# Prologue rework: direct scale broadcast, half-width condition weights, regrouped row sums and reordered start-up

A Trainium2 kernel in raw Bass, reviewed for correctness before it was run.

## The reference

~~~python
import numpy as np
import jax
import jax.numpy as jnp
def _softmax(x, axis=-1):
    return jax.nn.softmax(x, axis=axis)
def _gelu(x):
    return jax.nn.gelu(x, approximate=True)
def _silu(x):
    return jax.nn.silu(x)
def _sigmoid(x):
    return jax.nn.sigmoid(x)
def _layernorm(x, axis=-1, eps=1e-05):
    m = jnp.mean(x, axis=axis, keepdims=True)
    v = jnp.var(x, axis=axis, keepdims=True)
    return (x - m) / jnp.sqrt(v + eps)
def _scatter_add(tgt, idx, src, axis=0):
    return tgt.at[idx].add(src)
def _segment_sum(src, seg, n):
    return jax.ops.segment_sum(src, seg, n)
kernel_name = 'mk_adaln_ffn_d1_seqx_r4_6cd185'
def setup_inputs(seed: int=0):
    np.random.seed(seed)
    _w = jnp.asarray
    def _rec_inputs():
        import jax
        import jax.numpy as jnp
        _rk = jax.random.key(seed)
        x = -7.109e-05 + 0.9999 * jax.random.normal(jax.random.fold_in(_rk, 1), (64, 64, 1024), jnp.float32)
        _lenS = 64 - jax.random.randint(jax.random.fold_in(_rk, 7), (64,), 0, max(1, 64 // 4) + 1, jnp.int32)
        _lenS2 = 64 - jax.random.randint(jax.random.fold_in(_rk, 8), (64,), 0, max(1, 64 // 4) + 1, jnp.int32)
        itok_B_0_15 = jax.random.randint(jax.random.fold_in(_rk, 11), (64,), 0, 16, jnp.int32)
        return (x, itok_B_0_15)
    x, itok_B_0_15 = _rec_inputs()
    def _L0_cond_setup():
        import jax, jax.numpy as jnp
        import numpy as np
        NUM_CONDITIONS = 16
        IN_CH = 64
        OUT_CH = 64
        B = 64
        T = 1024
        key = jax.random.key(seed)
        k_x, k_w, k_c = jax.random.split(key, 3)
        x = jax.random.normal(k_x, (B, IN_CH, T), dtype=jnp.float32)
        bound = float(np.sqrt(6.0 / IN_CH))
        weights = jax.random.uniform(k_w, (NUM_CONDITIONS, IN_CH, OUT_CH), dtype=jnp.float32, minval=-bound, maxval=bound)
        condition = jax.random.randint(k_c, (B,), 0, NUM_CONDITIONS, dtype=jnp.int64)
        return {'x': x, 'weights': weights, 'condition': condition}
    _L0_cond_all = _L0_cond_setup()
    _L0_cond_in = {k: v for k, v in _L0_cond_all.items() if k in ('weights',)}
    del _L0_cond_all
    def _L0_ffn_setup():
        import jax, jax.numpy as jnp
        import numpy as np
        IN_FEATURES = 1024
        def _dequantize(qweight, scale, zero_point):
            N, K_packed = qweight.shape
            groups = K_packed // 3
            p = qweight.reshape(N, groups, 3)
            v0 = p[:, :, 0] & 63
            v1 = p[:, :, 0] >> 6 & 63
            v2 = p[:, :, 1] & 63
            v3 = p[:, :, 2] & 63
            unpacked = jnp.stack([v0, v1, v2, v3], axis=2).reshape(N, groups * 4)
            unpacked = unpacked[:, :IN_FEATURES]
            return (unpacked.astype(jnp.float32) - zero_point) * scale
        key = jax.random.key(seed)
        k1, k2, k3, k4, k5 = jax.random.split(key, 5)
        x = jax.random.normal(k1, (8, 512, 1024), dtype=jnp.float32)
        qweight = jax.random.randint(k2, (1024, 768), 0, 1024, dtype=jnp.int32)
        weight_scale = jax.random.uniform(k3, (1024, 1), dtype=jnp.float32) * 0.02 + 0.001
        weight_zero_point = jax.random.uniform(k4, (1024, 1), dtype=jnp.float32) * 63.0
        bias = jax.random.normal(k5, (1024,), dtype=jnp.float32)
        return {'x': x, 'qweight': qweight, 'weight_scale': weight_scale, 'weight_zero_point': weight_zero_point, 'bias': bias}
    _L0_ffn_all = _L0_ffn_setup()
    _L0_ffn_in = {k: v for k, v in _L0_ffn_all.items() if k in ('qweight', 'weight_scale', 'weight_zero_point', 'bias')}
    del _L0_ffn_all
    return {'x': x, 'itok_B_0_15': itok_B_0_15, 'L0_cond_weights': _L0_cond_in['weights'], 'L0_ffn_qweight': _L0_ffn_in['qweight'], 'L0_ffn_weight_scale': _L0_ffn_in['weight_scale'], 'L0_ffn_weight_zero_point': _L0_ffn_in['weight_zero_point'], 'L0_ffn_bias': _L0_ffn_in['bias']}
def reference(x, itok_B_0_15, L0_cond_weights, L0_ffn_qweight, L0_ffn_weight_scale, L0_ffn_weight_zero_point, L0_ffn_bias):
    import jax
    import jax.numpy as jnp
    def _L0_cond_ref(x, weights, condition):
        import jax, jax.numpy as jnp
        import numpy as np
        NUM_CONDITIONS = 16
        IN_CH = 64
        OUT_CH = 64
        B = 64
        T = 1024
        W = weights[condition]
        return jnp.einsum('bct,bcd->bdt', x, W)
    def _L0_ffn_ref(x, qweight, weight_scale, weight_zero_point, bias):
        import jax, jax.numpy as jnp
        import numpy as np
        IN_FEATURES = 1024
        def _dequantize(qweight, scale, zero_point):
            N, K_packed = qweight.shape
            groups = K_packed // 3
            p = qweight.reshape(N, groups, 3)
            v0 = p[:, :, 0] & 63
            v1 = p[:, :, 0] >> 6 & 63
            v2 = p[:, :, 1] & 63
            v3 = p[:, :, 2] & 63
            unpacked = jnp.stack([v0, v1, v2, v3], axis=2).reshape(N, groups * 4)
            unpacked = unpacked[:, :IN_FEATURES]
            return (unpacked.astype(jnp.float32) - zero_point) * scale
        w = _dequantize(qweight, weight_scale, weight_zero_point)
        return jnp.einsum('bsk,nk->bsn', x, w) + bias
    x = x + _L0_ffn_ref(_L0_cond_ref(x, L0_cond_weights, itok_B_0_15), L0_ffn_qweight, L0_ffn_weight_scale, L0_ffn_weight_zero_point, L0_ffn_bias)
    return x
_drawn_inputs = setup_inputs
def setup_inputs(seed=0):
    import zlib
    import numpy as np
    out = dict(_drawn_inputs(seed))
    spreads = {}
    factors = {}
    for name, (base, spread) in spreads.items():
        noise = np.random.default_rng([zlib.crc32(name.encode()), seed]).standard_normal(out[name].shape)
        drawn = base * np.exp(spread * noise) if base else spread * noise
        out[name] = jnp.asarray(drawn.astype(out[name].dtype))
    for name, factor in factors.items():
        out[name] = (out[name] * factor).astype(out[name].dtype)
    return out
~~~

## The kernel before

This version passed the check below.

~~~python
from contextlib import ExitStack
import concourse.bass as bass
from concourse import mybir
ALU = mybir.AluOpType
ACT = mybir.ActivationFunctionType
F32 = mybir.dt.float32
F32R = mybir.dt.float32r
BF16 = mybir.dt.bfloat16
I32 = mybir.dt.int32
I16 = mybir.dt.int16
P = 128
WARMUP = 9
QCENTER = 32.0
QMASK = 63
QBITS = 6
def adaln_ffn(nc: bass.Bass, x, cond, weights, qweight, scale, zero, bias, out):
    B, C, K = x.shape
    NCOND, _, S = weights.shape
    N, KP = qweight.shape
    assert C == S == P // 2 and N == K
    G = KP // 3
    KT = K // P
    NT = N // P
    H = 2
    NH = N // H
    TILES = B // 2
    RING = 4
    LEAD = 2
    PAIRS = [(j, j + 1) for j in range(0, RING, 2)]
    LOADLEAD = LEAD + RING
    TRIPS = TILES // RING
    assert TILES % RING == 0
    x_rows = x.rearrange("b c k -> (b c) k")
    out_rows = out.rearrange("b s n -> (b s) n")
    with ExitStack() as ctx:
        def sb(name, shape, dt):
            return ctx.enter_context(nc.sbuf_tensor(name, shape, dt))
        def psum(name, shape, dt):
            return ctx.enter_context(nc.psum_tensor(name, shape, dt))
        def sem(name):
            return ctx.enter_context(nc.semaphore(name))
        ids = sb("ids", [1, B], I32)
        x_sb = sb("x_sb", [P, RING, K], F32)
        w_sb = sb("w_sb", [P, RING, P], F32)
        y_hi = sb("y_hi", [P, RING, KT, P], F32R)
        y_lo = sb("y_lo", [P, RING, KT, P], F32R)
        qT = sb("qT", [P, KT, N], F32R)
        q_raw = sb("q_raw", [P, NT, KP], I32)
        q_int = sb("q_int", [P, 4, G, 4], I16)
        ident = sb("ident", [P, P], BF16)
        scale_row = sb("scale_row", [1, N], F32)
        ones = sb("ones", [1, P], F32)
        scale_bc = sb("scale_bc", [P, N], F32)
        bias_bc = sb("bias_bc", [P, N], F32)
        zs_bc = sb("zs_bc", [P, N], F32)
        xsum = sb("xsum", [P, RING], F32)
        ysum = sb("ysum", [P, RING], F32)
        warm = sb("warm", [P, 512], BF16)
        junk = sb("junk", [P, 2, K], BF16)
        resid = sb("resid", [P, RING, N], F32)
        o_sb = sb("o_sb", [P, 2, N], F32)
        y_ps = psum("y_ps", [P, 2, 2, KT, S], F32)
        o_ps = psum("o_ps", [P, H, NH], F32)
        ysum_ps = psum("ysum_ps", [P, 512], F32)
        qt_ps = psum("qt_ps", [P, KT, P], BF16)
        ysum_banks = [ysum_ps[:, :], qt_ps[:, :, :].bitcast(F32).rearrange("p t n -> p (t n)")]
        qt_banks = [qt_ps[:, :, :], o_ps[:, 1, :].bitcast(BF16).rearrange("p (t n) -> p t n", t=KT)]
        last_pieces = [(o_ps[:, 1, 0:NH // 2], NH, NH // 2),
                       (y_ps[:, 0, 0, :, :].rearrange("p t r -> p (t r)")[:, 0:NH // 2], NH + NH // 2, NH // 2)]
        ids_loaded = sem("ids_loaded")
        x_loaded = [sem(f"x_loaded{s}") for s in range(RING)]
        w_loaded = [sem(f"w_loaded{s}") for s in range(RING)]
        q_loaded = [sem(f"q_loaded{n}") for n in range(NT)]
        scale_loaded = sem("scale_loaded")
        zero_loaded = sem("zero_loaded")
        bias_loaded = sem("bias_loaded")
        w_zeroed = sem("w_zeroed")
        blank_ready = sem("blank_ready")
        ident_ready = sem("ident_ready")
        ones_ready = sem("ones_ready")
        scale_ps_ready = sem("scale_ps_ready")
        scale_ready = sem("scale_ready")
        zs_ready = sem("zs_ready")
        q_part = sem("q_part")
        qt_ps_ready = sem("qt_ps_ready")
        qt_ready = sem("qt_ready")
        warm_ready = sem("warm_ready")
        y_ps_ready = sem("y_ps_ready")
        y_hi_ready = sem("y_hi_ready")
        y_lo_ready = sem("y_lo_ready")
        xsum_ready = sem("xsum_ready")
        ysum_ps_ready = sem("ysum_ps_ready")
        ysum_ready = sem("ysum_ready")
        xbias_ready = sem("xbias_ready")
        resid_ready = sem("resid_ready")
        o_ps_ready = [sem(f"o_ps_ready{h}") for h in range(H)]
        scaled = [sem(f"scaled{h}") for h in range(H)]
        o_ready = [sem(f"o_ready{h}") for h in range(H)]
        o_stored = [[sem(f"o_stored{h}_{s}") for s in range(2)] for h in range(H)]
        block = ctx.enter_context(nc.Block())
        def x_arrived(eng, j, i):
            eng.wait_ge(x_loaded[j % RING], (i + j // RING + 1) * 16)
        def load_q(eng, n):
            eng.dma_start(q_raw[:, n, :], qweight[n * P:(n + 1) * P, :]).then_inc(q_loaded[n], 16)
        @block.sync
        def _(sp):
            def load_x(j, i):
                t = i * RING + j
                sp.dma_start(x_sb[:, j % RING, :],
                             x_rows[bass.ds(t * P, P), :]).then_inc(x_loaded[j % RING], 16)
            def load_w(j, i):
                t = i * RING + j
                picked = [sp.value_load(ids[0:1, bass.ds(t * 2 + half, 1)], min_val=0, max_val=NCOND - 1)
                          for half in range(2)]
                for half in range(2):
                    rows = slice(half * S, (half + 1) * S)
                    sp.dma_start(w_sb[rows, j % RING, rows],
                                 weights[bass.ds(picked[half], 1), :, :].rearrange("a c s -> (a c) s")
                                 ).then_inc(w_loaded[j % RING], 16)
            def reload(j, i):
                old = i * RING + j - RING + 1
                sp.wait_ge(y_ps_ready, old * 2)
                sp.wait_ge(ysum_ps_ready, old * 2)
                sp.wait_ge(xsum_ready, old)
                sp.wait_ge(xbias_ready, old)
                load_x(j, i)
                load_w(j, i)
            def store(j, i, h):
                t = i * RING + j
                sp.wait_ge(o_ready[h], t + 1)
                sp.dma_start(out_rows[bass.ds(t * P, P), h * NH:(h + 1) * NH],
                             o_sb[:, j % 2, h * NH:(h + 1) * NH]).then_inc(o_stored[h][j % 2], 16)
            def store_last():
                t = TILES - 1
                store(t % RING, t // RING, 0)
                for n, (_, col, width) in enumerate(last_pieces):
                    sp.wait_ge(o_ready[1], t + 1 + n)
                    sp.dma_start(out_rows[t * P:(t + 1) * P, col:col + width],
                                 o_sb[:, t % 2, col:col + width]).then_inc(o_stored[1][t % 2], 16)
            sp.dma_start(ids[:], cond.rearrange("(a b) -> a b", a=1)).then_inc(ids_loaded, 16)
            load_x(0, 0)
            sp.dma_start(scale_row[:], scale.rearrange("n a -> a n")).then_inc(scale_loaded, 16)
            sp.wait_ge(ids_loaded, 16)
            sp.wait_ge(w_zeroed, 1)
            load_w(0, 0)
            load_q(sp, 3)
            load_x(1, 0)
            load_w(1, 0)
            for n in range(4, NT):
                load_q(sp, n)
            sp.dma_start(bias_bc[:], bias.partition_broadcast(P)).then_inc(bias_loaded, 16)
            sp.dma_start(zs_bc[:], zero.rearrange("n a -> (n a)").partition_broadcast(P)).then_inc(zero_loaded, 16)
            load_x(2, 0)
            load_w(2, 0)
            load_x(3, 0)
            load_w(3, 0)
            reload(4, 0)
            reload(5, 0)
            store(0, 0, 0)
            reload(6, 0)
            store(0, 0, 1)
            store(1, 0, 0)
            reload(7, 0)
            store(2, 0, 0)
            store(1, 0, 1)
            reload(8, 0)
            store(2, 0, 1)
            reload(9, 0)
            def step(pair, i, loads=True):
                if loads:
                    for j in pair:
                        reload(j + LOADLEAD, i)
                for j in pair:
                    for h in range(H):
                        store(j, i, h)
            for h in range(H):
                store(3, 0, h)
            with sp.Fori(1, TRIPS - 2) as i:
                for pair in PAIRS:
                    step(pair, i)
            step(PAIRS[0], TRIPS - 2)
            step(PAIRS[1], TRIPS - 2, loads=False)
            step(PAIRS[0], TRIPS - 1, loads=False)
            for h in range(H):
                store(2, TRIPS - 1, h)
            store_last()
            for h in range(H):
                for s in range(2):
                    stores = TILES // 2 + (len(last_pieces) - 1) * (h == 1 and s == (TILES - 1) % 2)
                    sp.wait_ge(o_stored[h][s], 16 * stores)
        @block.tensor
        def _(pe):
            def wait_mix(j, i):
                t = i * RING + j
                x_arrived(pe, j, i)
                pe.wait_ge(w_loaded[j % RING], (i + j // RING + 1) * 32)
                if not isinstance(t, int) or t >= 2:
                    pe.wait_ge(y_lo_ready, (t - 1) * 2)
            def mix(j, i):
                slot = j % RING
                Q = P // 2
                for kt in range(KT):
                    for part in range(2):
                        for half in range(2):
                            rows = slice(half * C, (half + 1) * C)
                            k0 = kt * P + part * Q
                            last = nc.tensor.matmul(y_ps[part * Q:(part + 1) * Q, j % 2, half, kt, :],
                                                    x_sb[rows, slot, k0:k0 + Q], w_sb[rows, slot, rows],
                                                    start=True, stop=True)
                            if kt == KT - 1 and part == 1:
                                last.then_inc(y_ps_ready, 1)
            def sum_y(j, i):
                t = i * RING + j
                slot = j % RING
                pe.wait_ge(w_loaded[slot], (i + j // RING + 1) * 32)
                pe.wait_ge(xsum_ready, t + 1)
                if not isinstance(t, int) or t >= 1:
                    pe.wait_ge(ysum_ready, t)
                nc.tensor.matmul(ysum_ps[:, slot:slot + 1], w_sb[:, slot, :], xsum[:, slot:slot + 1],
                                 start=True, stop=True).then_inc(ysum_ps_ready, 2)
            q_cols = q_int[:, :, :, :].rearrange("p n g j -> p n (g j)").bitcast(BF16)
            def transpose_q(n):
                pe.wait_ge(q_part, 3 * (n + 1))
                if n >= 2:
                    pe.wait_ge(qt_ready, n - 1)
                for kt in range(KT):
                    last = nc.tensor.transpose(qt_banks[n % 2][:, kt, :], q_cols[:, n % 4, kt * P:(kt + 1) * P],
                                               ident[:])
                last.then_inc(qt_ps_ready, 1)
            def wait_linear(j, i, h):
                t = i * RING + j
                if h == 0:
                    pe.wait_ge(y_lo_ready, t * 2 + 2)
                if not isinstance(t, int) or t >= 1:
                    pe.wait_ge(scaled[h], t)
            def linear(j, i, h):
                wait_linear(j, i, h)
                products(o_ps[:, h, :], h * NH, NH, j % RING).then_inc(o_ps_ready[h], 1)
            def products(bank, col, width, slot, kts=range(KT), parts=(y_hi, y_lo)):
                for kt in kts:
                    for part in parts:
                        last = nc.tensor.matmul(bank, part[:, slot, kt, :], qT[:, kt, col:col + width],
                                                start=(kt == 0 and part is y_hi),
                                                stop=(kt == KT - 1 and part is y_lo))
                return last
            def wait_pair(pair, i):
                for j in pair:
                    wait_mix(j + LEAD, i)
                    pe.wait_ge(xsum_ready, i * RING + j + LEAD + 1)
                pe.wait_ge(ysum_ready, i * RING + pair[0] + LEAD)
            def sum_y_halves(j):
                slot = j % RING
                for half in range(2):
                    rows = slice(half * C, (half + 1) * C)
                    last = nc.tensor.matmul(ysum_banks[half][rows, slot:slot + 1], w_sb[rows, slot, rows],
                                            xsum[rows, slot:slot + 1], start=True, stop=True)
                    last.then_inc(ysum_ps_ready, 1)
            def step(pair, i, mixes=True, ahead=True):
                if mixes:
                    for j in pair:
                        sum_y_halves(j + LEAD)
                    for j in pair:
                        mix(j + LEAD, i)
                a, b = pair
                for h in range(H):
                    linear(a, i, h)
                linear(b, i, 0)
                pe.wait_ge(scaled[1], i * RING + b)
                products(o_ps[:, 1, :], NH, NH, b % RING, range(KT - 1))
                if ahead:
                    wait_pair((a + LEAD, b + LEAD), i)
                products(o_ps[:, 1, :], NH, NH, b % RING, range(KT - 1, KT)).then_inc(o_ps_ready[1], 1)
            def keep_warm(times):
                for _ in range(times):
                    nc.tensor.matmul(ysum_ps[:], warm[:, 0:P], warm[:], start=True, stop=True)
            def spread_scale(h):
                pe.wait_ge(scale_loaded, 16)
                if h:
                    pe.wait_ge(scale_ready, h)
                nc.tensor.matmul(ysum_ps[:], ones[:], scale_row[:, h * NH:(h + 1) * NH],
                                 start=True, stop=True).then_inc(scale_ps_ready, 1)
            def left_half(kts):
                return products(o_ps[:, 0, :], 0, NH, 1, kts)
            pe.wait_ge(warm_ready, 1)
            keep_warm(WARMUP)
            pe.wait_ge(ident_ready, 1)
            transpose_q(0)
            keep_warm(2)
            transpose_q(1)
            wait_mix(0, 0)
            mix(0, 0)
            pe.wait_ge(ones_ready, 1)
            spread_scale(0)
            transpose_q(2)
            pe.wait_ge(qt_ready, 2)
            pe.wait_ge(y_hi_ready, 2)
            products(o_ps[:, 0, 0:2 * P], 0, 2 * P, 0, parts=(y_hi,))
            wait_linear(0, 0, 0)
            products(o_ps[:, 0, 0:2 * P], 0, 2 * P, 0, parts=(y_lo,))
            transpose_q(3)
            wait_mix(1, 0)
            mix(1, 0)
            transpose_q(4)
            pe.wait_ge(qt_ready, 4)
            products(o_ps[:, 0, 2 * P:NH], 2 * P, NH - 2 * P, 0).then_inc(o_ps_ready[0], 1)
            spread_scale(1)
            wait_linear(1, 0, 0)
            left_half(range(0, 3))
            transpose_q(5)
            pe.wait_ge(scale_ready, 2)
            sum_y(0, 0)
            left_half(range(3, 6))
            transpose_q(6)
            left_half(range(6, KT)).then_inc(o_ps_ready[0], 1)
            sum_y(1, 0)
            transpose_q(7)
            wait_mix(2, 0)
            mix(2, 0)
            pe.wait_ge(qt_ready, NT)
            linear(0, 0, 1)
            sum_y(2, 0)
            linear(2, 0, 0)
            wait_mix(3, 0)
            mix(3, 0)
            sum_y(3, 0)
            linear(1, 0, 1)
            wait_mix(4, 0)
            mix(4, 0)
            sum_y(4, 0)
            linear(2, 0, 1)
            wait_mix(5, 0)
            mix(5, 0)
            sum_y(5, 0)
            linear(3, 0, 0)
            pe.wait_ge(scaled[1], 3)
            products(o_ps[:, 1, :], NH, NH, 3, range(KT - 1))
            wait_pair(PAIRS[0], 1)
            products(o_ps[:, 1, :], NH, NH, 3, range(KT - 1, KT)).then_inc(o_ps_ready[1], 1)
            with pe.Fori(1, TRIPS - 1) as i:
                for pair in PAIRS:
                    step(pair, i)
            step(PAIRS[0], TRIPS - 1, ahead=False)
            for h in range(H):
                linear(RING - 2, TRIPS - 1, h)
            linear(RING - 1, TRIPS - 1, 0)
            pe.wait_ge(scaled[1], TILES - 1)
            for bank, col, width in last_pieces:
                products(bank, col, width, RING - 1).then_inc(o_ps_ready[1], 1)
        @block.scalar
        def _(act):
            def sum_x(j, i):
                x_arrived(act, j, i)
                if not isinstance(i, int) or i * RING + j >= RING:
                    act.wait_ge(ysum_ps_ready, (i * RING + j - RING + 1) * 2)
                nc.scalar.activation(junk[:, j % 2, :], x_sb[:, j % RING, :], ACT.Copy,
                                     accum_out=xsum[:, j % RING:j % RING + 1]).then_inc(xsum_ready, 1)
            def high(j, i):
                t = i * RING + j
                for half in range(2):
                    act.wait_ge(y_ps_ready, t * 2 + half + 1)
                    cols = slice(half * S, (half + 1) * S)
                    nc.scalar.activation(y_hi[:, j % RING, :, cols], y_ps[:, j % 2, half, :, :],
                                         ACT.Copy).then_inc(y_hi_ready, 1)
            def copy_ysum(j, i):
                t = i * RING + j
                act.wait_ge(ysum_ps_ready, (t + 1) * 2)
                if not isinstance(t, int) or t >= RING:
                    act.wait_ge(resid_ready, t - RING + 1)
                slot = j % RING
                nc.scalar.activation(ysum[:, slot:slot + 1], ysum_ps[:, slot:slot + 1],
                                     ACT.Copy, scale=-1.0).then_inc(ysum_ready, 1)
            def copy_ysum_halves(j, i):
                t = i * RING + j
                slot = j % RING
                act.wait_ge(resid_ready, t - RING + 1)
                for half in range(2):
                    rows = slice(half * C, (half + 1) * C)
                    act.wait_ge(ysum_ps_ready, t * 2 + half + 1)
                    last = nc.scalar.activation(ysum[rows, slot:slot + 1], ysum_banks[half][rows, slot:slot + 1],
                                                ACT.Copy, scale=-1.0)
                last.then_inc(ysum_ready, 1)
            def place_q(n):
                act.wait_ge(qt_ps_ready, n + 1)
                nc.scalar.activation(qT[:, :, n * P:(n + 1) * P], qt_banks[n % 2].bitcast(I16), ACT.Copy,
                                     bias=-QCENTER).then_inc(qt_ready, 1)
            for n in range(3):
                load_q(act, n)
            place_q(0)
            place_q(1)
            high(0, 0)
            place_q(2)
            sum_x(0, 0)
            place_q(3)
            high(1, 0)
            place_q(4)
            sum_x(1, 0)
            place_q(5)
            copy_ysum(0, 0)
            place_q(6)
            sum_x(2, 0)
            place_q(7)
            copy_ysum(1, 0)
            high(2, 0)
            copy_ysum(2, 0)
            sum_x(3, 0)
            high(3, 0)
            copy_ysum(3, 0)
            sum_x(4, 0)
            def step(pair, i, sums=True):
                for j in pair:
                    high(j + LEAD, i)
                for j in pair:
                    copy_ysum_halves(j + LEAD, i)
                if sums:
                    for j in pair:
                        sum_x(j + 2 * LEAD, i)
            high(4, 0)
            copy_ysum(4, 0)
            sum_x(5, 0)
            high(5, 0)
            copy_ysum(5, 0)
            for t in range(6, 8):
                sum_x(t, 0)
            with act.Fori(1, TRIPS - 1) as i:
                for pair in PAIRS:
                    step(pair, i)
            step(PAIRS[0], TRIPS - 1, sums=False)
        @block.vector
        def _(dve):
            def unpack_q(n):
                dve.wait_ge(q_loaded[n], 16)
                words = q_raw[:, n, :].bitcast(I16).rearrange("p (g w e) -> p g w e", w=3, e=2)
                to = q_int[:, n % 4, :, :]
                if n >= 4:
                    dve.wait_ge(qt_ps_ready, n - 3)
                nc.vector.tensor_scalar(to[:, :, 0], words[:, :, 0, 0], QMASK, None,
                                        ALU.bitwise_and).then_inc(q_part, 1)
                nc.vector.tensor_scalar(to[:, :, 1], words[:, :, 0, 0], QBITS, QMASK,
                                        ALU.logical_shift_right, ALU.bitwise_and).then_inc(q_part, 1)
                nc.vector.tensor_scalar(to[:, :, 2:4], words[:, :, 1:3, 0], QMASK, None,
                                        ALU.bitwise_and).then_inc(q_part, 1)
            def low(j, i):
                t = i * RING + j
                for half in range(2):
                    dve.wait_ge(y_hi_ready, t * 2 + half + 1)
                    cols = slice(half * S, (half + 1) * S)
                    nc.vector.tensor_tensor(y_lo[:, j % RING, :, cols], y_ps[:, j % 2, half, :, :],
                                            y_hi[:, j % RING, :, cols].bitcast(F32),
                                            ALU.subtract).then_inc(y_lo_ready, 1)
            def residual(j, i):
                t = i * RING + j
                dve.wait_ge(xbias_ready, t + 1)
                dve.wait_ge(ysum_ready, t + 1)
                nc.vector.scalar_tensor_tensor(resid[:, j % RING, :], zs_bc[:], ysum[:, j % RING:j % RING + 1],
                                               resid[:, j % RING, :], ALU.mult, ALU.add).then_inc(resid_ready, 1)
            def scale_out(j, i, h):
                t = i * RING + j
                cols = slice(h * NH, (h + 1) * NH)
                dve.wait_ge(o_ps_ready[h], t + 1)
                if not isinstance(i, int):
                    dve.wait_ge(o_stored[h][j % 2], (i * (RING // 2) + j // 2) * 16)
                elif t >= 2:
                    dve.wait_ge(o_stored[h][j % 2], t // 2 * 16)
                nc.vector.tensor_tensor(o_sb[:, j % 2, cols], o_ps[:, h, :], scale_bc[:, cols],
                                        ALU.mult).then_inc(scaled[h], 1)
            def add_residual(j, i, h):
                t = i * RING + j
                cols = slice(h * NH, (h + 1) * NH)
                dve.wait_ge(scaled[h], t + 1)
                dve.wait_ge(resid_ready, t + 1)
                nc.vector.tensor_tensor(o_sb[:, j % 2, cols], o_sb[:, j % 2, cols],
                                        resid[:, j % RING, cols], ALU.add).then_inc(o_ready[h], 1)
            def finish(j, i, h):
                scale_out(j, i, h)
                add_residual(j, i, h)
            def place_scale(h):
                dve.wait_ge(scale_ps_ready, h + 1)
                nc.vector.tensor_copy(scale_bc[:, h * NH:(h + 1) * NH], ysum_ps[:]).then_inc(scale_ready, 1)
            nc.vector.memset(warm[:], 0.0).then_inc(warm_ready, 1)
            nc.vector.memset(ones[:], 1.0).then_inc(ones_ready, 1)
            for n in range(3):
                unpack_q(n)
            low(0, 0)
            unpack_q(3)
            place_scale(0)
            unpack_q(4)
            unpack_q(5)
            low(1, 0)
            dve.wait_ge(scale_ready, 1)
            scale_out(0, 0, 0)
            place_scale(1)
            unpack_q(6)
            unpack_q(7)
            dve.wait_ge(zero_loaded, 16)
            dve.wait_ge(scale_ready, 2)
            nc.vector.scalar_tensor_tensor(zs_bc[:], zs_bc[:], QCENTER, scale_bc[:],
                                           ALU.subtract, ALU.mult).then_inc(zs_ready, 1)
            scale_out(1, 0, 0)
            dve.wait_ge(zs_ready, 1)
            residual(0, 0)
            low(2, 0)
            add_residual(0, 0, 0)
            finish(0, 0, 1)
            residual(1, 0)
            add_residual(1, 0, 0)
            scale_out(2, 0, 0)
            low(3, 0)
            scale_out(1, 0, 1)
            residual(2, 0)
            add_residual(2, 0, 0)
            add_residual(1, 0, 1)
            low(4, 0)
            finish(2, 0, 1)
            low(5, 0)
            residual(3, 0)
            for h in range(H):
                finish(3, 0, h)
            def step(pair, i, lows=True):
                if lows:
                    for j in pair:
                        low(j + LEAD, i)
                for j in pair:
                    residual(j, i)
                    for h in range(H):
                        finish(j, i, h)
            with dve.Fori(1, TRIPS - 1) as i:
                for pair in PAIRS:
                    step(pair, i)
            step(PAIRS[0], TRIPS - 1)
            residual(2, TRIPS - 1)
            for h in range(H):
                finish(2, TRIPS - 1, h)
            residual(RING - 1, TRIPS - 1)
            finish(RING - 1, TRIPS - 1, 0)
            t = TILES - 1
            dve.wait_ge(o_stored[1][t % 2], t // 2 * 16)
            for n, (bank, col, width) in enumerate(last_pieces):
                cols = slice(col, col + width)
                dve.wait_ge(o_ps_ready[1], t + 1 + n)
                nc.vector.tensor_tensor(o_sb[:, t % 2, cols], bank, scale_bc[:, cols], ALU.mult).then_inc(scaled[1], 1)
                dve.wait_ge(scaled[1], t + 1 + n)
                nc.vector.tensor_tensor(o_sb[:, t % 2, cols], o_sb[:, t % 2, cols], resid[:, t % RING, cols],
                                        ALU.add).then_inc(o_ready[1], 1)
        @block.gpsimd
        def _(pool):
            nc.gpsimd.memset(w_sb[:], 0.0).then_inc(w_zeroed, 1)
            nc.gpsimd.memset(ident[:], 0.0).then_inc(blank_ready, 1)
            pool.wait_ge(blank_ready, 1)
            nc.gpsimd.affine_select(out=ident[:], in_=ident[:], compare_op=ALU.not_equal, fill=1.0, base=0,
                                    pattern=[[-1, P]], channel_multiplier=1).then_inc(ident_ready, 1)
            pool.wait_ge(bias_loaded, 16)
            pool.wait_ge(q_part, 3 * NT)
            def add_bias(j, i):
                x_arrived(pool, j, i)
                if not isinstance(i, int) or i * RING + j >= RING:
                    for h in range(H):
                        pool.wait_ge(o_ready[h], i * RING + j - RING + 1)
                nc.gpsimd.tensor_tensor(resid[:, j % RING, :], x_sb[:, j % RING, :], bias_bc[:],
                                        ALU.add).then_inc(xbias_ready, 1)
            for j in range(RING):
                add_bias(j, 0)
            with pool.Fori(1, TRIPS) as i:
                for j in range(RING):
                    add_bias(j, i)
_INS = ['x', 'itok_B_0_15', 'L0_cond_weights', 'L0_ffn_qweight', 'L0_ffn_weight_scale',
        'L0_ffn_weight_zero_point', 'L0_ffn_bias']
def kernel(**inputs):
    import numpy as _np
    import concourse.bacc as _bacc
    from concourse import mybir as _mybir
    from concourse.bass_utils import run_bass_kernel_spmd as _run
    nc = _bacc.Bacc("TRN2", target_bir_lowering=False, num_devices=1)
    arrays, args = {}, []
    for name in _INS:
        a = _np.ascontiguousarray(inputs[name])
        arrays[f"in_{name}_dram"] = a
        args.append(nc.dram_tensor(f"in_{name}_dram", a.shape, _mybir.dt.from_np(a.dtype), kind="ExternalInput").ap())
    args.append(nc.dram_tensor("out_0_dram", inputs["x"].shape, _mybir.dt.float32, kind="ExternalOutput").ap())
    adaln_ffn(nc, *args)
    r = _run(nc, [arrays], core_ids=[0])
    return r.results[0]["out_0_dram"]
~~~

## The change

The change shortens the start-up. It drops the zero-padded block-diagonal weight buffer and the matmul that spread the scale row, and loads scale, bias and zero point as broadcast rows from the Activation queue. One row-sum routine now serves both the prologue and the loop; it alternates output partitions so that neighbouring tiles land in different quadrants. The first tile's left half is finished in two column pieces. Mixes and row sums of the first six tiles are grouped so that TensorE switches work less often.

~~~diff
--- before.py
+++ after.py
@@ -40,17 +40,15 @@
         def sem(name):
             return ctx.enter_context(nc.semaphore(name))
         ids = sb("ids", [1, B], I32)
         x_sb = sb("x_sb", [P, RING, K], F32)
-        w_sb = sb("w_sb", [P, RING, P], F32)
+        w_sb = sb("w_sb", [P, RING, S], F32)
         y_hi = sb("y_hi", [P, RING, KT, P], F32R)
         y_lo = sb("y_lo", [P, RING, KT, P], F32R)
         qT = sb("qT", [P, KT, N], F32R)
         q_raw = sb("q_raw", [P, NT, KP], I32)
         q_int = sb("q_int", [P, 4, G, 4], I16)
         ident = sb("ident", [P, P], BF16)
-        scale_row = sb("scale_row", [1, N], F32)
-        ones = sb("ones", [1, P], F32)
         scale_bc = sb("scale_bc", [P, N], F32)
         bias_bc = sb("bias_bc", [P, N], F32)
         zs_bc = sb("zs_bc", [P, N], F32)
         xsum = sb("xsum", [P, RING], F32)
@@ -73,14 +71,11 @@
         q_loaded = [sem(f"q_loaded{n}") for n in range(NT)]
         scale_loaded = sem("scale_loaded")
         zero_loaded = sem("zero_loaded")
         bias_loaded = sem("bias_loaded")
-        w_zeroed = sem("w_zeroed")
         blank_ready = sem("blank_ready")
         ident_ready = sem("ident_ready")
-        ones_ready = sem("ones_ready")
-        scale_ps_ready = sem("scale_ps_ready")
-        scale_ready = sem("scale_ready")
+        left_scaled = sem("left_scaled")
         zs_ready = sem("zs_ready")
         q_part = sem("q_part")
         qt_ps_ready = sem("qt_ps_ready")
         qt_ready = sem("qt_ready")
@@ -101,8 +96,10 @@
         def x_arrived(eng, j, i):
             eng.wait_ge(x_loaded[j % RING], (i + j // RING + 1) * 16)
         def load_q(eng, n):
             eng.dma_start(q_raw[:, n, :], qweight[n * P:(n + 1) * P, :]).then_inc(q_loaded[n], 16)
+        def load_row(eng, dst, src, s):
+            eng.dma_start(dst[:], src.partition_broadcast(P)).then_inc(s, 16)
         @block.sync
         def _(sp):
             def load_x(j, i):
                 t = i * RING + j
@@ -113,9 +110,9 @@
                 picked = [sp.value_load(ids[0:1, bass.ds(t * 2 + half, 1)], min_val=0, max_val=NCOND - 1)
                           for half in range(2)]
                 for half in range(2):
                     rows = slice(half * S, (half + 1) * S)
-                    sp.dma_start(w_sb[rows, j % RING, rows],
+                    sp.dma_start(w_sb[rows, j % RING, :],
                                  weights[bass.ds(picked[half], 1), :, :].rearrange("a c s -> (a c) s")
                                  ).then_inc(w_loaded[j % RING], 16)
             def reload(j, i):
                 old = i * RING + j - RING + 1
@@ -138,35 +135,29 @@
                     sp.dma_start(out_rows[t * P:(t + 1) * P, col:col + width],
                                  o_sb[:, t % 2, col:col + width]).then_inc(o_stored[1][t % 2], 16)
             sp.dma_start(ids[:], cond.rearrange("(a b) -> a b", a=1)).then_inc(ids_loaded, 16)
             load_x(0, 0)
-            sp.dma_start(scale_row[:], scale.rearrange("n a -> a n")).then_inc(scale_loaded, 16)
             sp.wait_ge(ids_loaded, 16)
-            sp.wait_ge(w_zeroed, 1)
             load_w(0, 0)
-            load_q(sp, 3)
             load_x(1, 0)
             load_w(1, 0)
             for n in range(4, NT):
                 load_q(sp, n)
-            sp.dma_start(bias_bc[:], bias.partition_broadcast(P)).then_inc(bias_loaded, 16)
-            sp.dma_start(zs_bc[:], zero.rearrange("n a -> (n a)").partition_broadcast(P)).then_inc(zero_loaded, 16)
-            load_x(2, 0)
-            load_w(2, 0)
-            load_x(3, 0)
-            load_w(3, 0)
+            for j in range(2, RING):
+                load_x(j, 0)
+                load_w(j, 0)
             reload(4, 0)
             reload(5, 0)
             store(0, 0, 0)
-            reload(6, 0)
             store(0, 0, 1)
             store(1, 0, 0)
+            store(1, 0, 1)
+            reload(6, 0)
             reload(7, 0)
             store(2, 0, 0)
-            store(1, 0, 1)
             reload(8, 0)
+            reload(9, 0)
             store(2, 0, 1)
-            reload(9, 0)
             def step(pair, i, loads=True):
                 if loads:
                     for j in pair:
                         reload(j + LOADLEAD, i)
@@ -204,21 +195,12 @@
                         for half in range(2):
                             rows = slice(half * C, (half + 1) * C)
                             k0 = kt * P + part * Q
                             last = nc.tensor.matmul(y_ps[part * Q:(part + 1) * Q, j % 2, half, kt, :],
-                                                    x_sb[rows, slot, k0:k0 + Q], w_sb[rows, slot, rows],
+                                                    x_sb[rows, slot, k0:k0 + Q], w_sb[rows, slot, :],
                                                     start=True, stop=True)
                             if kt == KT - 1 and part == 1:
                                 last.then_inc(y_ps_ready, 1)
-            def sum_y(j, i):
-                t = i * RING + j
-                slot = j % RING
-                pe.wait_ge(w_loaded[slot], (i + j // RING + 1) * 32)
-                pe.wait_ge(xsum_ready, t + 1)
-                if not isinstance(t, int) or t >= 1:
-                    pe.wait_ge(ysum_ready, t)
-                nc.tensor.matmul(ysum_ps[:, slot:slot + 1], w_sb[:, slot, :], xsum[:, slot:slot + 1],
-                                 start=True, stop=True).then_inc(ysum_ps_ready, 2)
             q_cols = q_int[:, :, :, :].rearrange("p n g j -> p n (g j)").bitcast(BF16)
             def transpose_q(n):
                 pe.wait_ge(q_part, 3 * (n + 1))
                 if n >= 2:
@@ -247,19 +229,19 @@
                 for j in pair:
                     wait_mix(j + LEAD, i)
                     pe.wait_ge(xsum_ready, i * RING + j + LEAD + 1)
                 pe.wait_ge(ysum_ready, i * RING + pair[0] + LEAD)
-            def sum_y_halves(j):
+            def sum_y(j):
                 slot = j % RING
                 for half in range(2):
                     rows = slice(half * C, (half + 1) * C)
-                    last = nc.tensor.matmul(ysum_banks[half][rows, slot:slot + 1], w_sb[rows, slot, rows],
-                                            xsum[rows, slot:slot + 1], start=True, stop=True)
-                    last.then_inc(ysum_ps_ready, 1)
+                    place = (half + j) % 2
+                    nc.tensor.matmul(ysum_banks[half][place * S:(place + 1) * S, slot:slot + 1], w_sb[rows, slot, :],
+                                     xsum[rows, slot:slot + 1], start=True, stop=True).then_inc(ysum_ps_ready, 1)
             def step(pair, i, mixes=True, ahead=True):
                 if mixes:
                     for j in pair:
-                        sum_y_halves(j + LEAD)
+                        sum_y(j + LEAD)
                     for j in pair:
                         mix(j + LEAD, i)
                 a, b = pair
                 for h in range(H):
@@ -272,14 +254,8 @@
                 products(o_ps[:, 1, :], NH, NH, b % RING, range(KT - 1, KT)).then_inc(o_ps_ready[1], 1)
             def keep_warm(times):
                 for _ in range(times):
                     nc.tensor.matmul(ysum_ps[:], warm[:, 0:P], warm[:], start=True, stop=True)
-            def spread_scale(h):
-                pe.wait_ge(scale_loaded, 16)
-                if h:
-                    pe.wait_ge(scale_ready, h)
-                nc.tensor.matmul(ysum_ps[:], ones[:], scale_row[:, h * NH:(h + 1) * NH],
-                                 start=True, stop=True).then_inc(scale_ps_ready, 1)
             def left_half(kts):
                 return products(o_ps[:, 0, :], 0, NH, 1, kts)
             pe.wait_ge(warm_ready, 1)
             keep_warm(WARMUP)
@@ -288,50 +264,48 @@
             keep_warm(2)
             transpose_q(1)
             wait_mix(0, 0)
             mix(0, 0)
-            pe.wait_ge(ones_ready, 1)
-            spread_scale(0)
             transpose_q(2)
+            transpose_q(3)
             pe.wait_ge(qt_ready, 2)
             pe.wait_ge(y_hi_ready, 2)
             products(o_ps[:, 0, 0:2 * P], 0, 2 * P, 0, parts=(y_hi,))
             wait_linear(0, 0, 0)
-            products(o_ps[:, 0, 0:2 * P], 0, 2 * P, 0, parts=(y_lo,))
-            transpose_q(3)
+            products(o_ps[:, 0, 0:2 * P], 0, 2 * P, 0, parts=(y_lo,)).then_inc(o_ps_ready[0], 1)
             wait_mix(1, 0)
             mix(1, 0)
+            pe.wait_ge(qt_ready, 4)
+            pe.wait_ge(left_scaled, 1)
+            products(o_ps[:, 0, 2 * P:NH], 2 * P, NH - 2 * P, 0).then_inc(o_ps_ready[0], 1)
             transpose_q(4)
-            pe.wait_ge(qt_ready, 4)
-            products(o_ps[:, 0, 2 * P:NH], 2 * P, NH - 2 * P, 0).then_inc(o_ps_ready[0], 1)
-            spread_scale(1)
+            transpose_q(5)
             wait_linear(1, 0, 0)
-            left_half(range(0, 3))
-            transpose_q(5)
-            pe.wait_ge(scale_ready, 2)
-            sum_y(0, 0)
-            left_half(range(3, 6))
+            left_half(range(0, KT // 2))
             transpose_q(6)
-            left_half(range(6, KT)).then_inc(o_ps_ready[0], 1)
-            sum_y(1, 0)
+            left_half(range(KT // 2, KT)).then_inc(o_ps_ready[0], 1)
             transpose_q(7)
-            wait_mix(2, 0)
-            mix(2, 0)
+            for j in (2, 3):
+                wait_mix(j, 0)
+            pe.wait_ge(qt_ready, 7)
+            pe.wait_ge(xsum_ready, 2)
+            for j in (0, 1):
+                sum_y(j)
+            for j in (2, 3):
+                mix(j, 0)
             pe.wait_ge(qt_ready, NT)
             linear(0, 0, 1)
-            sum_y(2, 0)
             linear(2, 0, 0)
-            wait_mix(3, 0)
-            mix(3, 0)
-            sum_y(3, 0)
             linear(1, 0, 1)
-            wait_mix(4, 0)
-            mix(4, 0)
-            sum_y(4, 0)
+            for j in (4, 5):
+                wait_mix(j, 0)
+            pe.wait_ge(xsum_ready, 6)
+            pe.wait_ge(ysum_ready, 2)
+            for j in (2, 3, 4, 5):
+                sum_y(j)
+            for j in (4, 5):
+                mix(j, 0)
             linear(2, 0, 1)
-            wait_mix(5, 0)
-            mix(5, 0)
-            sum_y(5, 0)
             linear(3, 0, 0)
             pe.wait_ge(scaled[1], 3)
             products(o_ps[:, 1, :], NH, NH, 3, range(KT - 1))
             wait_pair(PAIRS[0], 1)
@@ -351,8 +325,10 @@
             def sum_x(j, i):
                 x_arrived(act, j, i)
                 if not isinstance(i, int) or i * RING + j >= RING:
                     act.wait_ge(ysum_ps_ready, (i * RING + j - RING + 1) * 2)
+                elif j >= 2:
+                    act.wait_ge(xsum_ready, j - 1)
                 nc.scalar.activation(junk[:, j % 2, :], x_sb[:, j % RING, :], ACT.Copy,
                                      accum_out=xsum[:, j % RING:j % RING + 1]).then_inc(xsum_ready, 1)
             def high(j, i):
                 t = i * RING + j
@@ -360,66 +336,61 @@
                     act.wait_ge(y_ps_ready, t * 2 + half + 1)
                     cols = slice(half * S, (half + 1) * S)
                     nc.scalar.activation(y_hi[:, j % RING, :, cols], y_ps[:, j % 2, half, :, :],
                                          ACT.Copy).then_inc(y_hi_ready, 1)
-            def copy_ysum(j, i):
-                t = i * RING + j
-                act.wait_ge(ysum_ps_ready, (t + 1) * 2)
+            def copy_ysum(j, i, newer=0):
+                t = i * RING + j
+                slot = j % RING
                 if not isinstance(t, int) or t >= RING:
                     act.wait_ge(resid_ready, t - RING + 1)
-                slot = j % RING
-                nc.scalar.activation(ysum[:, slot:slot + 1], ysum_ps[:, slot:slot + 1],
-                                     ACT.Copy, scale=-1.0).then_inc(ysum_ready, 1)
-            def copy_ysum_halves(j, i):
-                t = i * RING + j
-                slot = j % RING
-                act.wait_ge(resid_ready, t - RING + 1)
                 for half in range(2):
                     rows = slice(half * C, (half + 1) * C)
-                    act.wait_ge(ysum_ps_ready, t * 2 + half + 1)
-                    last = nc.scalar.activation(ysum[rows, slot:slot + 1], ysum_banks[half][rows, slot:slot + 1],
+                    place = (half + j) % 2
+                    act.wait_ge(ysum_ps_ready, (t + newer + 1) * 2)
+                    last = nc.scalar.activation(ysum[rows, slot:slot + 1],
+                                                ysum_banks[half][place * S:(place + 1) * S, slot:slot + 1],
                                                 ACT.Copy, scale=-1.0)
                 last.then_inc(ysum_ready, 1)
             def place_q(n):
                 act.wait_ge(qt_ps_ready, n + 1)
                 nc.scalar.activation(qT[:, :, n * P:(n + 1) * P], qt_banks[n % 2].bitcast(I16), ACT.Copy,
                                      bias=-QCENTER).then_inc(qt_ready, 1)
-            for n in range(3):
+            for n in range(NT // 2):
                 load_q(act, n)
+            load_row(act, scale_bc, scale.rearrange("n a -> (n a)"), scale_loaded)
+            load_row(act, bias_bc, bias, bias_loaded)
+            load_row(act, zs_bc, zero.rearrange("n a -> (n a)"), zero_loaded)
+            sum_x(0, 0)
             place_q(0)
             place_q(1)
             high(0, 0)
             place_q(2)
-            sum_x(0, 0)
             place_q(3)
             high(1, 0)
+            sum_x(1, 0)
             place_q(4)
-            sum_x(1, 0)
             place_q(5)
-            copy_ysum(0, 0)
             place_q(6)
             sum_x(2, 0)
             place_q(7)
+            copy_ysum(0, 0, 1)
             copy_ysum(1, 0)
             high(2, 0)
-            copy_ysum(2, 0)
-            sum_x(3, 0)
             high(3, 0)
-            copy_ysum(3, 0)
-            sum_x(4, 0)
+            for t in range(3, 6):
+                sum_x(t, 0)
+            for t in range(2, 6):
+                copy_ysum(t, 0, 5 - t)
             def step(pair, i, sums=True):
                 for j in pair:
                     high(j + LEAD, i)
                 for j in pair:
-                    copy_ysum_halves(j + LEAD, i)
+                    copy_ysum(j + LEAD, i)
                 if sums:
                     for j in pair:
                         sum_x(j + 2 * LEAD, i)
             high(4, 0)
-            copy_ysum(4, 0)
-            sum_x(5, 0)
             high(5, 0)
-            copy_ysum(5, 0)
             for t in range(6, 8):
                 sum_x(t, 0)
             with act.Fori(1, TRIPS - 1) as i:
                 for pair in PAIRS:
@@ -455,9 +426,9 @@
                                                resid[:, j % RING, :], ALU.mult, ALU.add).then_inc(resid_ready, 1)
             def scale_out(j, i, h):
                 t = i * RING + j
                 cols = slice(h * NH, (h + 1) * NH)
-                dve.wait_ge(o_ps_ready[h], t + 1)
+                dve.wait_ge(o_ps_ready[h], t + 1 + (h == 0))
                 if not isinstance(i, int):
                     dve.wait_ge(o_stored[h][j % 2], (i * (RING // 2) + j // 2) * 16)
                 elif t >= 2:
                     dve.wait_ge(o_stored[h][j % 2], t // 2 * 16)
@@ -472,47 +443,44 @@
                                         resid[:, j % RING, cols], ALU.add).then_inc(o_ready[h], 1)
             def finish(j, i, h):
                 scale_out(j, i, h)
                 add_residual(j, i, h)
-            def place_scale(h):
-                dve.wait_ge(scale_ps_ready, h + 1)
-                nc.vector.tensor_copy(scale_bc[:, h * NH:(h + 1) * NH], ysum_ps[:]).then_inc(scale_ready, 1)
             nc.vector.memset(warm[:], 0.0).then_inc(warm_ready, 1)
-            nc.vector.memset(ones[:], 1.0).then_inc(ones_ready, 1)
-            for n in range(3):
+            for n in range(NT // 2):
                 unpack_q(n)
             low(0, 0)
-            unpack_q(3)
-            place_scale(0)
+            dve.wait_ge(scale_loaded, 16)
+            dve.wait_ge(o_ps_ready[0], 1)
+            nc.vector.tensor_tensor(o_sb[:, 0, 0:2 * P], o_ps[:, 0, 0:2 * P], scale_bc[:, 0:2 * P],
+                                    ALU.mult).then_inc(left_scaled, 1)
             unpack_q(4)
             unpack_q(5)
             low(1, 0)
-            dve.wait_ge(scale_ready, 1)
-            scale_out(0, 0, 0)
-            place_scale(1)
+            dve.wait_ge(o_ps_ready[0], 2)
+            nc.vector.tensor_tensor(o_sb[:, 0, 2 * P:NH], o_ps[:, 0, 2 * P:NH], scale_bc[:, 2 * P:NH],
+                                    ALU.mult).then_inc(scaled[0], 1)
             unpack_q(6)
             unpack_q(7)
             dve.wait_ge(zero_loaded, 16)
-            dve.wait_ge(scale_ready, 2)
             nc.vector.scalar_tensor_tensor(zs_bc[:], zs_bc[:], QCENTER, scale_bc[:],
                                            ALU.subtract, ALU.mult).then_inc(zs_ready, 1)
             scale_out(1, 0, 0)
             dve.wait_ge(zs_ready, 1)
             residual(0, 0)
             low(2, 0)
+            low(3, 0)
+            scale_out(0, 0, 1)
             add_residual(0, 0, 0)
-            finish(0, 0, 1)
+            add_residual(0, 0, 1)
             residual(1, 0)
             add_residual(1, 0, 0)
             scale_out(2, 0, 0)
-            low(3, 0)
-            scale_out(1, 0, 1)
+            finish(1, 0, 1)
             residual(2, 0)
             add_residual(2, 0, 0)
-            add_residual(1, 0, 1)
             low(4, 0)
+            low(5, 0)
             finish(2, 0, 1)
-            low(5, 0)
             residual(3, 0)
             for h in range(H):
                 finish(3, 0, h)
             def step(pair, i, lows=True):
@@ -542,9 +510,8 @@
                 nc.vector.tensor_tensor(o_sb[:, t % 2, cols], o_sb[:, t % 2, cols], resid[:, t % RING, cols],
                                         ALU.add).then_inc(o_ready[1], 1)
         @block.gpsimd
         def _(pool):
-            nc.gpsimd.memset(w_sb[:], 0.0).then_inc(w_zeroed, 1)
             nc.gpsimd.memset(ident[:], 0.0).then_inc(blank_ready, 1)
             pool.wait_ge(blank_ready, 1)
             nc.gpsimd.affine_select(out=ident[:], in_=ident[:], compare_op=ALU.not_equal, fill=1.0, base=0,
                                     pattern=[[-1, P]], channel_multiplier=1).then_inc(ident_ready, 1)
~~~

## The check

The check is the build for the chip, then a run in the instruction-level simulator with its race detector on. The run must end, and the outputs must be finite and agree with the reference within bounds. The ways it can end:

A. it passes
B. a data race: two accesses to the same memory (SBUF, PSUM or DRAM) that nothing orders, a PSUM bank conflict among them
C. a semaphore race: a wait that different increments can meet, or an increment or clear that is not ordered with a wait and can change what the wait sees
D. deadlock or hang: instructions wait on each other for ever, whether the build finds the cycle, the simulator stops, or the run times out
E. NaN or inf turns up in an output or on the way
F. wrong values: finite, but they differ from the reference by more than the check allows
G. a read of memory that was never written or still holds another tile's data, or an access out of bounds
H. the build refuses the kernel: no space, an operand or instruction that the hardware rules do not allow, or a check of the builder such as low-precision accumulation
I. the chip stops the program with an error

## The review, before the run

**PSUM row-sum banks (safe).** `sum_y` writes `ysum_banks[half]` at partitions `place * S`.
- Tiles 0 and 1 follow `pe.wait_ge(qt_ready, 7)`, so `place_q(6)` has left `qt_ps`. Transpose 7 uses the `o_ps` bank.
- `copy_ysum(0, 0, 1)` waits for 4, after both sums. Tiles 2 to 5 all wait for 12. PE starts that group only after `ysum_ready` reaches 2.
- In the loop, `high` of both tiles waits on mixes issued after both sums. `wait_pair` waits for all older copies.
- `place` uses the same parity on both sides, so values return to the right `ysum` rows. The copy shifts partitions between 0 and 64, both quadrant starts.

**First output tile (safe).** `o_ps_ready[0]` gets one extra increment, matched by `t + 1 + (h == 0)`. The right-hand products wait on `left_scaled`, so VectorE is out of that bank. The left write of `o_sb` is ordered before `add_residual` through `left_scaled`, PE and `o_ps_ready[0] >= 2`. Tile 1 waits for 3 and tile 2 for 4, as PE produces them.

**Deadlock (none found).**
- PE needs `xsum_ready >= 6` before sums 2 to 5. ACT's `sum_x(5)` itself waits only for `ysum_ps_ready >= 4` and x5, and the `high(2)` and `high(3)` ahead of it need mixes 2 and 3, which PE issues before that wait.
- x5 comes from `reload(5, 0)`, which needs `ysum_ps_ready >= 4` and `xbias_ready >= 2`. Both are available by then.
- `reload(6, 0)` needs sum 2, which needs x4 and x5, already issued.
- Copies 4 and 5 need `resid_ready` 1 and 2, which VectorE produces earlier.
- All stores and reloads 4 to 9 are still present.

**Weights and rows (safe).** Only diagonal blocks of `w_sb` are read now, and each half is filled by DMA before the 32 count, so the memset is not needed. `scale_bc`, `bias_bc` and `zs_bc` each have their own semaphore, and their readers wait on it.

**Other reuse (safe).** `xsum` slots are rewritten after `ysum_ps_ready`. `y_hi` and `y_lo` slots 0 and 1 are rewritten after mixes 4 and 5, which PE issues behind the linears of tiles 0 and 1. `y_ps` is covered by `y_lo_ready`.

**Least trusted: `junk` in `sum_x`.** ACT writes `junk[:, j % 2, :]`, so tile t rewrites the slot of tile t-2. The old prologue put a `copy_ysum` between them, and that copy's wait proved the older sum complete. The new code replaces that with `act.wait_ge(xsum_ready, j - 1)`, but only in the `elif` branch, so only for tiles 2 and 3.

Tile 4 takes the first branch and waits for `ysum_ps_ready >= 2`.
- PE issued sums 0 and 1 after `xsum_ready >= 2`, which covers `sum_x(0)` and `sum_x(1)`, not `sum_x(2)`.
- Waits in between do not help. The copies wait for 4, from the same PE group.
- `high(3)` waits for mix 3. PE had then seen only `qt_ready` 7, from before `sum_x(2)`.
- `sum_x(3)` waits for 2. The x4 load was issued after `xsum_ready >= 1`.
- So nothing orders `sum_x(4)` after `sum_x(2)` on `junk[:, 0, :]`.

Tile 5 has the same gap against `sum_x(3)` on `junk[:, 1, :]`, with only `sum_x(4)` between them. Tiles 6 and 7 are safe, because copies 2 to 5 follow PE's `xsum_ready >= 6`. The loop is safe through `wait_pair`.

Both writes are on ACT and the data is never read, so the values cannot be wrong. The question is whether the detector counts two unsynchronised writes of one engine. A write-only buffer with two slots, and the new explicit wait for tiles 2 and 3, both suggest that it does. The Trainium skill's VectorE page says that program order on one engine does not make a read-after-write safe. That supports a detector wanting a semaphore, though it speaks of reads.

**Numerics and build.** The arithmetic is the same fp32 work. Adding a bool to a register expression and the partition shift on ACT are small build risks.

Chances: A 0.33, B 0.54, C 0.02, D 0.03, E 0.01, F 0.02, G 0.01, H 0.03, I 0.01.

Forecast: B

## The result

The version failed with a data race.

~~~text
RaceCondition: Single-core race (core 0)
WRITE(junk) without proper synchronization with prior op WRITE(junk) which is Activation instruction #21, but this WRITE is only synchronized with Activation instructions through #20.
Prior Instruction I-1878 : ACT Activation wait:S[xsum_ready]>=1 out=[dt.bfloat16@junk_set:[[2048, 128], [1, 1024]], dt.float32@xsum_set+2:[[4, 128], [1, 1]]] in=[dt.float32@x_sb_set+2048:[[4096, 128], [1, 1024]], 0, 1, 0] func=ActivationFunctionType.Copy  update:S[xsum_ready]++1
Current Instruction I-1902 : ACT Activation wait:S[ysum_ps_ready]>=2 out=[dt.bfloat16@junk_set:[[2048, 128], [1, 1024]], dt.float32@xsum_set:[[4, 128], [1, 1]]] in=[dt.float32@x_sb_set:[[4096, 128], [1, 1024]], 0, 1, 0] func=ActivationFunctionType.Copy  update:S[xsum_ready]++1
~~~

## The repair

A later version passed the same check. Against the failing version:

~~~diff
--- before.py
+++ after.py
@@ -326,7 +326,7 @@
                 x_arrived(act, j, i)
                 if not isinstance(i, int) or i * RING + j >= RING:
                     act.wait_ge(ysum_ps_ready, (i * RING + j - RING + 1) * 2)
-                elif j >= 2:
+                if isinstance(i, int) and j >= 2:
                     act.wait_ge(xsum_ready, j - 1)
                 nc.scalar.activation(junk[:, j % 2, :], x_sb[:, j % RING, :], ACT.Copy,
                                      accum_out=xsum[:, j % RING:j % RING + 1]).then_inc(xsum_ready, 1)
~~~

## Why

**The fault.** `sum_x` writes a scratch row that nobody reads, `junk[:, j % 2, :]`. With two slots, tile t overwrites the row of tile t-2. The accumulated result goes to `xsum`, which has four slots.

**Who met.** The prior instruction writes `junk` slot 0 and `xsum_set+2`, and waits `S[xsum_ready]>=1`. That is `sum_x(2, 0)`: slot 2, with `j - 1` = 1. The current one writes `junk` slot 0 and `xsum` slot 0, and waits `S[ysum_ps_ready]>=2`. That is `sum_x(4, 0)`, since (4 - 4 + 1) * 2 = 2.

**Why no wait covers it.** Before the change, `copy_ysum(2, 0)` and `copy_ysum(3, 0)` stood before `sum_x(4, 0)`. The sum each waited for came from a PE instruction that had itself waited `xsum_ready >= t + 1`, so ACT learned that `sum_x(2)` had finished. The change moves copies 2 to 5 behind `sum_x(3)` to `sum_x(5)`.

The replacement is `elif j >= 2: act.wait_ge(xsum_ready, j - 1)`. Tile 4 satisfies `i * RING + j >= RING`, so it takes the first branch and never reaches that wait. Its own wait for 2 on `ysum_ps_ready` points at sums that PE issued after `qt_ready` 7 and `xsum_ready` 2. `place_q(7)`, the copies of tiles 0 and 1, `high(2)`, `high(3)`, `sum_x(3)` and the x4 load prove no more.

**The numbers.** If ACT's stream is counted from 1 with its seven DMA starts included, `place_q(6)` is #20 and `sum_x(2)` is #21. `place_q(6)` makes `qt_ready` 7, the newest ACT instruction PE had confirmed. This matches the message's "through #20". How the tool numbers instructions is not shown, so the count is a match, not a proof.

**The repair.** `if isinstance(i, int) and j >= 2:` separates the new wait from the `ysum_ps_ready` wait, so prologue tiles from 4 on get both. Only `sum_x` increments `xsum_ready`, in ACT order, so `j - 1` marks the end of `sum_x(j - 2)`. Tile 4 waits for 3 and tile 5 for 4.

For tiles 2 and 3 the wait is unchanged. For tiles 6 and 7 it adds nothing needed, because copies 2 to 5 already follow PE's `xsum_ready` of 6. In the loop `i` is not an int, so the loop is untouched; there `wait_pair` gives the order.

This is a real ordering on the producer's completion, so it cures the race and does not merely silence the check. The added wait cannot deadlock, since it is met by ACT's own earlier instructions.

**Not settled.** The message shows one pair. By the same reading tile 5 against `sum_x(3)` was also unordered, and a repair of tile 4 alone would leave it (not run). The rest of the change, including the PSUM regrouping and the split left half, needed no repair: the later version passes with only this line altered.

## On a chip

Probably only the checker objects: no line in the kernel reads `junk`, so whichever write lands last, the output is unchanged. That rests on the code; nothing shown measures whether two ScalarE writes with no wait between them can land out of order, though the Trainium skill's PSUM page says the ScalarE queue is strict FIFO.

## The review in hindsight

The forecast was right, and it named the instruction pair the tool reported. The step that decided it was reading the branch: "Tile 4 takes the first branch and waits for `ysum_ps_ready >= 2`." It then checked the copies, `high(3)`, `sum_x(3)` and the x4 load, and found that PE "had then seen only `qt_ready` 7, from before `sum_x(2)`". It did not list `place_q(7)` and `high(2)`, which prove no more. That fits the message, where the prior write is "#21" and the order reaches "through #20".

It left 0.33 on a pass because it could not tell whether the detector counts two writes by one engine. The page it cited covers read-after-write, and it said so. The better clue was the one it also used: a write-only buffer for which the change adds an explicit wait on tiles 2 and 3. No real flaw shows. The message names one pair, so its claim about tile 5 was not seen, but the repair covers that tile too.

## What to carry to other kernels

When instructions are regrouped, list which waits the moved ones supplied to their neighbours, scratch outputs that nobody reads included. Here the detector treated two writes by one engine to the same bytes as a race when no wait covered the first, even though both sat in one instruction stream. When a new wait replaces such implied order, evaluate its condition for every call: an `elif` behind a start-up test can skip exactly the tiles that need it. For a wait on another engine's increment, check which waits that engine had passed before the incrementing instruction; its later waits are not covered.
